# A change to a kernel

A Trainium2 kernel in raw Bass. Each change is traced through the code before it is run; then its result is given, and at the end why.

## The inputs

From the reference program:

~~~python
kernel_name = 'mk_conv_seq_d2_conv_nhwc256_r2_46553b'
~~~

The reference program's inputs, by name, type and shape:

~~~text
x: float32 [32, 56, 56, 128]
L0_conv_w1: float32 [1, 1, 128, 64]
L0_conv_g1: float32 [64]
L0_conv_b1: float32 [64]
L0_conv_m1: float32 [64]
L0_conv_v1: float32 [64]
L0_conv_w2: float32 [3, 3, 2, 64]
L0_conv_g2: float32 [64]
L0_conv_b2: float32 [64]
L0_conv_m2: float32 [64]
L0_conv_v2: float32 [64]
L0_conv_w3: float32 [1, 1, 64, 128]
L0_conv_g3: float32 [128]
L0_conv_b3: float32 [128]
L0_conv_m3: float32 [128]
L0_conv_v3: float32 [128]
L1_conv_norm1_w: float32 [128]
L1_conv_norm1_b: float32 [128]
L1_conv_qkv_w: float32 [384, 128]
L1_conv_proj_w: float32 [128, 128]
L1_conv_proj_b: float32 [128]
L1_conv_cpb_w1: float32 [256, 2]
L1_conv_cpb_b1: float32 [256]
L1_conv_cpb_w2: float32 [8, 256]
L1_conv_h_times: float32 []
L1_conv_pow_para: float32 []
L1_conv_ws_scalar: float32 []
L1_conv_ws_scalar2: float32 []
L1_conv_norm2_w: float32 [128]
L1_conv_norm2_b: float32 [128]
L1_conv_fc1_w: float32 [512, 128]
L1_conv_fc1_b: float32 [512]
L1_conv_fc2_w: float32 [128, 512]
L1_conv_fc2_b: float32 [128]
~~~

## The kernel

This version passes the check below. Parts that the changes do not touch are left out, as marked.

~~~python
import numpy as np
from collections import namedtuple
from contextlib import ExitStack
import concourse.bass as bass
from concourse import mybir
B, H, W, C = 32, 56, 56, 128
MID = 64
TAPS = 9
HEADS, D = 8, 16
WIN, SHIFT = 7, 3
N = WIN * WIN
STRIPS = H // WIN
WINS = W // WIN
PAIRS = WINS // 2
PT = 2 * N
ST = WINS * N
NS = B * STRIPS
QUADS = 4
QROWS = 64
HID = 4 * C
HC = HID // 128
REL = (2 * WIN - 1) ** 2
# ... lines 23 to 25 left out
ROWS = 8
CHUNKS = H // ROWS
CT = 2 * W
TILES = ROWS * W // CT
CHT = ROWS * W
HP = W + 2
BPAIRS = B // 2
LEAD = 5
MOVES = PAIRS + 1
# ... lines 35 to 40 left out
    img = np.zeros((H, W))
# ... lines 42 to 54 left out
    row = np.arange(PT) // N
# ... lines 56 to 63 left out
        self.fixed = isinstance(k, int)
        self.n = c if self.fixed else 2 * k + c
        self.u = c % 2
        self.half = c // 2 if self.fixed else k + c // 2
    def back(self, d):
        return Strip(self.k, self.c - d)
    def there(self):
        return not self.fixed or 0 <= self.c < NS
def wait(e, sem, value):
    if not isinstance(value, int) or value > 0:
        e.wait_ge(sem, value)
# ... lines 75 to 82 left out
def over_chunks(e, step, bias_steps):
    for c in range(CHUNKS + 2):
        step(0, c)
        bias_steps(c)
# ... lines 87 to 97 stand in the diff
    fp32r = mybir.dt.float32r
    ALU = mybir.AluOpType
    ACT = mybir.ActivationFunctionType
    AX = mybir.AxisListType
    ctx = ExitStack()
    with ctx:
        def sb(name, shape, dtype=fp32):
            return ctx.enter_context(nc.sbuf_tensor(name, shape, dtype))
# ... lines 106 to 111 stand in the diff
        vmask = sb("vmask_sb", [PT, HEADS, D])
# ... lines 113 to 121 stand in the diff
        b3 = sb("b3", [128, 4, C])
        b3_var, b3_rstd, b3_scale, b3_shift, b3_bias = [sb(f"b3_{i}", [128, C]) for i in range(5)]
        wqkv = sb("wqkv", [C, 3 * C])
# ... lines 125 to 136 stand in the diff
        par = sb("par", [2, 4])
# ... lines 138 to 140 left out
        t_prod, t_mag, t_sign, t_scaled, t_exp, t_pow, t_signed, tab = [sb(f"tab{i}", [2, REL]) for i in range(8)]
# ... lines 142 to 144 left out
        biasm = sb("biasm", [128, 2, QUADS, PAIRS, 2, N])
# ... lines 146 to 180 stand in the diff
        xct_ps = [sem(f"xct_ps{m}") for m in range(2)]
# ... lines 182 to 208 stand in the diff
        @block_.sync
        def _(sp):
            def conv_load_in(dst, src):
                CONV_LOADS.append(dst)
                sp.dma_start(dst, src).then_inc(conv_load, 16)
            def load(dst, src):
                LOADS.append(dst)
                sp.dma_start(dst, src).then_inc(wload, 16)
# ... lines 217 to 242 left out
                conv_load_in(w2raw[:, t, :], bass.AP(tensor=a["w2"].tensor, offset=t * 2 * MID,
                                                     ap=[[0, MID], [MID, 2], [1, MID]]))
# ... lines 245 to 249 left out
            load(vmask[:], a["vmask"].rearrange("p (h d) -> p h d", h=HEADS))
# ... lines 251 to 258 stand in the diff
            load(projb[:], everywhere("proj_b", PT))
# ... lines 260 to 302 left out
            def block(dram, img, r, c, nj):
                d = dram[img, bass.ds(r, WIN), c:c + nj, :]
                return d.rearrange("i j c -> j i c")
            def load_strip(img, s, u):
                n = STRIPS * img + s
                wait(sp, xn_sb, n - 1)
                wait(sp, res1_sb, n - 1)
                for p in range(PAIRS):
# ... lines 311 to 327 stand in the diff
                for s in range(STRIPS):
                    if s + LEAD < STRIPS:
# ... lines 330 to 344 stand in the diff
                    for i in range(CPB // 128):
                        mm = nc.tensor.matmul(bank[6][:, REL * i:REL * i + REL], cpbw1[:, 128 * i:128 * i + 128],
                                              tab[:], start=True, stop=True)
                    mm.then_inc(prep, 1)
# ... lines 349 to 365 left out
            def conv1(gp, c):
                n = CHUNKS * gp + c
                wait(pe, h1_sb, n)
                for m in range(2):
                    pe.wait_ge(xct_sb[m], n + 1)
                    mm = nc.tensor.matmul(bank[2][MID * m:MID * m + MID, 0:CHT], w1[:], xct[:, m, :],
                                          start=True, stop=True)
                mm.then_inc(conv1_ps, 1)
            def conv2(gp, c):
# ... lines 375 to 387 stand in the diff
                pe.wait_ge(h2_sb, n + 1)
                wait(pe, xc_summed, 2 * n)
                for m in range(2):
                    for t in range(TILES):
                        mm = nc.tensor.matmul(bank[4 + m][0:CT, C * t:C * t + C],
                                              h2[MID * m:MID * m + MID, c % 2, CT * t:CT * t + CT],
                                              w3[MID * m:MID * m + MID, :], start=True, stop=True)
                    mm.then_inc(conv3_ps[m], 1)
            def convs(gp, c):
# ... lines 397 to 403 left out
                    conv3(gp, c - 2)
# ... lines 405 to 410 stand in the diff
                for p in range(PAIRS):
                    mm = nc.tensor.transpose(ring[:, PT * p:PT * p + PT], src[:, p, :], ident[0:PT, 0:PT])
                mm.then_inc(full, 1)
            def values(t, j):
                wait(pe, b_out[j], b_before(t, 0))
# ... lines 416 to 424 left out
            def scores(t, r, i):
                pe.wait_ge(a_out, A_JOBS * t.n + 3)
                wait(pe, s_out, QUADS * (t.n - 1) + 2 * r + 2)
                for w in range(4 * i, 4 * i + 4):
                    p, v = divmod(w, 2)
                    for q in (2 * r, 2 * r + 1):
                        mm = nc.tensor.matmul(bank[q][QROWS * v:QROWS * v + QROWS, 2 * N * p:2 * N * p + 2 * N],
# ... lines 432 to 434 left out
                if i == 1:
# ... lines 436 to 489 stand in the diff
                if t3.there():
# ... lines 491 to 505 left out
                if t3.there():
                    hidden(t3, 3)
# ... lines 508 to 534 stand in the diff
            def step(name, *args, **kw):
                at(act, name)
                nc.scalar.activation(*args, **kw).then_inc(prep, 1)
# ... lines 538 to 556 left out
            act.wait_ge(prep, len(CONV_PREP))
            def xct_out(gp, c):
                n = CHUNKS * gp + c
                act.wait_ge(xct_ps[0], n + 1)
                wait(act, conv1_ps, n)
                nc.scalar.activation(xct[:, 0, :], bank[0][:, 0:CHT], ACT.Copy).then_inc(xct_sb[0], 1)
            def h1_out(gp, c):
                n = CHUNKS * gp + c
# ... lines 565 to 571 stand in the diff
                n = CHUNKS * gp + c
                act.wait_ge(conv2_ps, n + 1)
                wait(act, conv3_ps[1], n if c == 0 else CHUNKS * gp + max(c - 1, 0))
                nc.scalar.activation(h2[:, c % 2, :], bank[3][:, 0:CHT], ACT.Relu,
                                     scale=bn_scale[:, 1:2], bias=bn_bias[:, 1:2]).then_inc(h2_sb, 1)
# ... lines 577 to 599 left out
            def q_out(t):
                act.wait_ge(a_full, A_JOBS * t.n + 2)
                wait(act, s_full, 2 * t.n)
                nc.scalar.activation(qt[:, :, 0:N], RA[:, 0:ST].rearrange("c (w n) -> c w n", n=N),
                                     ACT.Copy).then_inc(a_out, 1)
            def k_out(t):
                act.wait_ge(a_full, A_JOBS * t.n + 3)
                for hh in range(2):
                    i = nc.scalar.activation(km[:, :, hh, :], RA[:, 0:ST].rearrange("c (w n) -> c w n", n=N),
                                             ACT.Identity, scale=headmask[:, hh:hh + 1])
# ... lines 610 to 640 stand in the diff
                    gelu(t3, 1)
# ... lines 642 to 647 left out
                if t1.there():
# ... lines 649 to 665 stand in the diff
            def step(name, f, *args, **kw):
# ... lines 667 to 683 stand in the diff
                    step("softplus", V.tensor_tensor, out=par_sp[:, 0:3], in0=par_pos[:, 0:3], in1=par_ln[:, 0:3],
# ... lines 685 to 688 left out
                    step("product", V.tensor_scalar, t_prod[:], coords[:], par_sp[:, 0:1], None, ALU.mult)
                if c == 4:
                    step("scaled", V.tensor_scalar, t_scaled[:], t_mag[:], par_sp[:, 1:2], 1e-6, ALU.mult, ALU.add)
                    step("exponent", V.tensor_copy, t_exp[:], sig[:].to_broadcast([2, REL]))
                if c == 5:
# ... lines 694 to 704 stand in the diff
                dve.wait_ge(xct_ps[1], n + 1)
                wait(dve, conv1_ps, n)
# ... lines 707 to 715 stand in the diff
                for m in range(2):
                    dve.wait_ge(conv3_ps[m], n + 1)
                    x_m = xc[:, c, m].rearrange("p t c -> p (t c)")
                    V.tensor_tensor(out=x_m, in0=bank[4 + m][0:CT, :], in1=x_m, op=ALU.add).then_inc(xc_summed, 1)
# ... lines 720 to 729 left out
            dve.wait_ge(tb_load, 16 * PT)
# ... lines 731 to 734 left out
            i.then_inc(biasm_done, 1)
# ... lines 736 to 748 stand in the diff
                        b = biasm[:, int(t.n % STRIPS == STRIPS - 1), q]
                    else:
                        b = biasm[:, bass.ds((t.half % (STRIPS // 2)) // (STRIPS // 2 - 1), 1), q]
# ... lines 752 to 801 stand in the diff
            def strips(t):
# ... lines 803 to 822 stand in the diff
                    x2_out(t1)
            over_strips(dve, strips)
        @block_.gpsimd
        def _(pool):
            P = nc.gpsimd
            def step(name, f, *args, **kw):
                at(pool, name)
                f(*args, **kw).then_inc(prep, 1)
            def tt(o, x, y_, op):
                return P.tensor_tensor(out=o, in0=x, in1=y_, op=op)
            step("half", P.memset, half[:], -0.5)
# ... lines 834 to 839 stand in the diff
                    ("b3", b3, b3_shift, b3_rstd, b3_scale, b3_bias, b3_var)):
# ... lines 841 to 846 left out
            def convs(gp, c):
                if c < CHUNKS:
# ... lines 849 to 851 left out
                    P.tensor_tensor(out=x_c, in0=x_c, in1=b3_bias[0:CT].unsqueeze(1).to_broadcast(
                        [CT, 2 * TILES, C]), op=ALU.add).then_inc(xc_biased, 1)
            def bias_steps(c):
                if c == 4:
                    step("power", tt, t_pow[:], t_scaled[:], t_exp[:], ALU.pow)
# ... lines 857 to 891 stand in the diff
                for r in range(2):
                    pool.wait_ge(max_done, 2 * t.n + r + 1)
                    s_r = sc[:, t.u, 2 * r:2 * r + 2].rearrange("p q k h m -> p (q k h) m")
# ... lines 895 to 910 stand in the diff
# ... lines 911 to 937 left out
~~~

## The check

Each version is built for the chip and then run in the instruction-level simulator with its race detector on. The run must end, and the outputs must be finite and agree with the reference within bounds. A version can fail by a data race, a semaphore race, a deadlock, NaN or inf, wrong values, a read of memory that it has not written, or a refusal by the build. The simulator fills memory that was never written with NaN and refuses most reads of bytes that still belong to an earlier tile.

## Change 1, to the kernel above

~~~diff
--- before.py
+++ after.py
@@ -87,11 +87,12 @@
     with e.Fori(1, BPAIRS) as gp:
         for c in range(CHUNKS + 2):
             step(gp, c)
-CONV_PREP = ["border", "half", "quarter", "relb_clear", "qt_clear",
+CONV_PREP = ["border", "half", "quarter", "relb_clear", "qt_clear", "st_clear",
              "bn_var", "bn_rstd", "bn_scale", "bn_shift", "bn_bias",
              "b3_var", "b3_rstd", "b3_scale", "b3_shift", "b3_bias", "w3", "w2", "w2_hi", "w2_lo"]
 BIAS_PREP = ["abs", "exp", "ln", "positive", "softplus", "denominator", "sigmoid", "recip", "product", "magnitude",
-             "sign", "scaled", "exponent", "power", "signed", "tab", "hidden_ps", "hidden", "table_ps", "table", "ones"]
+             "sign", "scaled", "exponent", "power", "signed", "tab", "hidden_ps", "hidden", "table_ps", "table",
+             "fc1_hi", "fc1_lo", "fc2_hi", "fc2_lo"]
 PREP = CONV_PREP + BIAS_PREP
 def program(nc, a, out):
     fp32 = mybir.dt.float32
@@ -106,6 +107,7 @@
         def sem(name):
             return ctx.enter_context(nc.semaphore(name))
         x1_dram = nc.dram_tensor("x1_scratch", (B, H + SHIFT, W, C), fp32, kind="Internal").ap()
+        wrap_dram = nc.dram_tensor("wrap_scratch", (B, WIN, W, C), fp32, kind="Internal").ap()
         tb_dram = nc.dram_tensor("tb_scratch", (HEADS, REL), fp32, kind="Internal").ap()
         ident = sb("ident_sb", [128, 128])
         headmask = sb("headmask_sb", [C, 2])
@@ -113,9 +115,6 @@
         winmask = sb("winmask_sb", [128, 2, PAIRS, N])
         groupmask = sb("groupmask_sb", [128, 2, MID])
         w1 = sb("w1_sb", [C, MID])
-        w2raw = sb("w2raw", [128, TAPS, MID])
-        w2 = sb("w2_sb", [128, TAPS, 2, MID])
-        w2_hi, w2_lo = [sb(f"w2_{i}", [128, TAPS, 2 * MID], fp32r) for i in ("hi", "lo")]
         w3 = sb("w3_sb", [128, C])
         bn = sb("bn", [128, 4, 2])
         bn_var, bn_rstd, bn_scale, bn_shift, bn_bias = [sb(f"bn_{i}", [128, 2]) for i in range(5)]
@@ -125,12 +124,12 @@
         wproj = sb("wproj", [C, C])
         projb = sb("projb", [PT, C])
         ln = sb("ln", [C, 4])
-        fc1 = sb("fc1", [C, HID])
         fc1b = sb("fc1b", [128, HC])
-        fc2 = sb("fc2", [128, HC, C])
         fc2b = sb("fc2b", [PT, C])
+        w2_parts, fc1_parts, fc2_parts = [[sb(f"{n}_{i}", shape, fp32r)[:] for i in ("hi", "lo")] for n, shape in (
+            ("w2", [128, TAPS, 2 * MID]), ("fc1", [C, HID]), ("fc2", [128, HC, C]))]
         half = sb("half", [128, C])
-        quarter = sb("quarter", [PT, PAIRS])
+        quarter = sb("quarter", [PT, 2, PAIRS])
         cpbw1 = sb("cpbw1", [2, CPB])
         cpbb1 = sb("cpbb1", [128, CPB // 128])
         cpbw2 = sb("cpbw2", [128, CPB // 128, HEADS])
@@ -146,35 +145,44 @@
         xc = sb("xc", [CT, CHUNKS, 2, TILES, C])
         xct = sb("xct", [C, 2, CHT])
         h1 = sb("h1", [128, 2, CHT])
-        h1_hi, h1_lo = [sb(f"h1_{i}", [128, HP, HP], fp32r) for i in ("hi", "lo")]
+        h1_parts = [sb(f"h1_{i}", [128, HP, HP], fp32r) for i in ("hi", "lo")]
         h2 = sb("h2", [128, 2, CHT])
         x1 = sb("x1", [PT, 2, PAIRS, C])
         xn = sb("xn", [PT, PAIRS, C])
         res1 = sb("res1", [PT, 2, PAIRS, C])
         res2 = sb("res2", [PT, 2, PAIRS, C])
-        st = [sb(f"stats{i}", [PT, PAIRS, 6]) for i in range(2)]
-        lnp = [sb(f"lnp{i}", [PT, 10, PAIRS]) for i in range(2)]
+        st = sb("st", [PT, 2, PAIRS, 6])
+        lnp = sb("lnp", [PT, 10, 2, PAIRS])
         xt = sb("xt", [C, WINS, 2, N])
         qt = sb("qt", [C, WINS, QROWS])
         km = sb("km", [C, WINS, 2, N])
-        vb = sb("vb", [PT, 2, WINS, HEADS, D + 1])
+        vb = sb("vb", [PT, 2, WINS, HEADS, D])
         sc = sb("sc", [128, 2, QUADS, PAIRS, 2, N])
         mx = sb("mx", [128, 2, 2, PAIRS, 2])
         pt = sb("pt", [PT, PAIRS, QUADS, 2 * QROWS])
-        rsum = sb("rsum", [128, PAIRS, HEADS])
-        on = sb("on", [128, PAIRS, C])
+        staging = sc[:].rearrange("p u q k h m -> p (u q k h m)")
+        w2raw, w2, fc1, fc2 = [staging[:, n0:n1] for n0, n1 in (
+            (0, TAPS * MID), (TAPS * MID, 3 * TAPS * MID),
+            (3 * TAPS * MID, 3 * TAPS * MID + HID), (3 * TAPS * MID + HID, 3 * TAPS * MID + 2 * HID))]
+        w2raw = w2raw.rearrange("p (t o) -> p t o", t=TAPS)
+        w2 = w2.rearrange("p (t o) -> p t o", t=TAPS)
+        fc2 = fc2.rearrange("p (c o) -> p c o", c=HC)
+        rsum, sums = [sb(i, [128, 2, 2, PAIRS, 2]) for i in ("rsum", "sums")]
         ot = sb("ot", [C, PAIRS, PT])
         x2 = sb("x2", [PT, PAIRS, C])
         z = sb("z", [PT, PAIRS, C])
         zt = sb("zt", [C, ST])
-        g = sb("g", [128, HC, ST])
+        zt_parts = [sb(f"zt_{i}", [C, ST], fp32r) for i in ("hi", "lo")]
+        g = sb("g", [128, 2, ST])
+        g_parts = [sb(f"g_{i}", [128, HC, ST], fp32r) for i in ("hi", "lo")]
+        yt = sb("yt", [C, ST])
         y = sb("y", [PT, 2, PAIRS, C])
         bank = [ctx.enter_context(nc.psum_tensor(f"bank{i}", [128, 512], fp32)) for i in range(8)]
         RA, RB, RC = bank[4], bank[5:7], bank[7]
         A_JOBS = 3
-        B_JOBS = 5
+        B_JOBS = 4
         SMALL = 6
-        C_JOBS = 6
+        C_JOBS = 5
         conv_load, wload, prep, tb_store, tb_load = sem("conv_load"), sem("wload"), sem("prep"), sem("tb_store"), sem("tb_load")
         xc_in = [sem(f"xc_in{c}") for c in range(CHUNKS)]
         xc_out = [sem(f"xc_out{c}") for c in range(CHUNKS)]
@@ -182,27 +190,27 @@
         xct_sb = [sem(f"xct_sb{m}") for m in range(2)]
         conv3_ps = [sem(f"conv3_ps{m}") for m in range(2)]
         xc_biased, xc_summed, xc_relu = sem("xc_biased"), sem("xc_summed"), sem("xc_relu")
-        h1_split = sem("h1_split")
+        h1_split, zt_split, g_split = sem("h1_split"), sem("zt_split"), sem("g_split")
         conv1_ps, h1_sb, conv2_ps, h2_sb = sem("conv1_ps"), sem("h1_sb"), sem("conv2_ps"), sem("h2_sb")
         biasm_done = sem("biasm_done")
         x1_in = [sem(f"x1_in{u}") for u in range(2)]
         y_out = [sem(f"y_out{u}") for u in range(2)]
+        wrapped = sem("wrapped")
         stats = [sem(f"stats_sem{i}") for i in range(2)]
-        small = [sem(f"small{i}") for i in range(2)]
+        small = sem("small")
         xn_sb, z_sb, res1_sb, res2_sb = sem("xn_sb"), sem("z_sb"), sem("res1_sb"), sem("res2_sb")
         a_full, a_out, c_full, c_out = sem("a_full"), sem("a_out"), sem("c_full"), sem("c_out")
+        hidden_full, hidden_out = sem("hidden_full"), sem("hidden_out")
         b_full = [sem(f"b_full{j}") for j in range(2)]
         b_out = [sem(f"b_out{j}") for j in range(2)]
         s_full, s_out, max_done, sub_done, exp_done = [sem(n) for n in
                                                        ("s_full", "s_out", "max_done", "sub_done", "exp_done")]
-        rsum_done = sem("rsum_done")
+        sums_done, rsum_done, divided = sem("sums_done"), sem("rsum_done"), sem("divided")
         CONV_LOADS, LOADS = [], []
         def b_before(t, job):
             if job == 0:
                 return B_JOBS * t.n - (B_JOBS - 1)
             return B_JOBS * t.n + job + (1 if t.back(-1).there() else 0)
-        def y_stored(u, n):
-            return 16 * MOVES * n + (16 * MOVES * (WIN - 1) * (n // (STRIPS // 2)) if u else 0)
         block_ = ctx.enter_context(nc.Block())
         def at(e, name):
             wait(e, prep, PREP.index(name))
@@ -251,8 +259,8 @@
             load(winmask[:].rearrange("p a k m -> p (a k m)"), a["winmask"])
             load(wqkv[:], a["qkv_wT"])
             load(wproj[:], a["proj_wT"])
-            load(fc1[:], a["fc1_wT"])
-            load(fc2[:], a["fc2_wT"].rearrange("(c p) n -> p c n", p=128))
+            load(fc1, a["fc1_wT"])
+            load(fc2, a["fc2_wT"].rearrange("(c p) n -> p c n", p=128))
             with nc.allow_non_contiguous_dma(reason="a few hundred elements, once"):
                 load(fc1b[:], a["fc1_b"].rearrange("(c p) -> p c", p=128))
                 load(cpbb1[:], a["cpb_b1"].rearrange("(c p) -> p c", p=128))
@@ -311,17 +319,19 @@
                     for c, j0, nj in columns(p):
                         sp.dma_start(x1[WIN * j0:WIN * (j0 + nj), u, p, :],
                                      block(x1_dram, img, WIN * s + SHIFT, c, nj)).then_inc(x1_in[u], 16)
-            def store_strip(img, s, u, last=False):
+            def store_strip(img, s, u):
                 sp.wait_ge(c_out, C_JOBS * (STRIPS * img + s + 1))
+                wraps = s == STRIPS - 1
+                dst, row = (wrap_dram, 0) if wraps else (out, WIN * s + SHIFT)
                 for p in range(PAIRS):
                     for c, j0, nj in columns(p):
-                        if not last:
-                            sp.dma_start(block(out, img, WIN * s + SHIFT, c, nj),
-                                         y[WIN * j0:WIN * (j0 + nj), u, p, :]).then_inc(y_out[u], 16)
-                            continue
-                        for i in range(WIN):
-                            rows = y[WIN * j0 + i:WIN * (j0 + nj - 1) + i + 1:WIN, u, p, :]
-                            sp.dma_start(out[img, (WIN * s + SHIFT + i) % H, c:c + nj, :], rows).then_inc(y_out[u], 16)
+                        sp.dma_start(block(dst, img, row, c, nj),
+                                     y[WIN * j0:WIN * (j0 + nj), u, p, :]).then_inc(y_out[u], 16)
+                if wraps:
+                    sp.wait_ge(y_out[u], 16 * MOVES * (STRIPS // 2) * (img + 1))
+                    below = WIN - SHIFT
+                    sp.dma_start(out[img, H - below:H], wrap_dram[img, 0:below]).then_inc(wrapped, 16)
+                    sp.dma_start(out[img, 0:SHIFT], wrap_dram[img, below:WIN]).then_inc(wrapped, 16)
             for s in range(LEAD):
                 load_strip(0, s, s % 2)
             with sp.Fori(0, B - 1) as img:
@@ -330,15 +340,21 @@
                         load_strip(img, s + LEAD, (s + LEAD) % 2)
                     else:
                         load_strip(img + 1, s + LEAD - STRIPS, (s + LEAD) % 2)
-                    store_strip(img, s, s % 2, s == STRIPS - 1)
+                    store_strip(img, s, s % 2)
             for s in range(STRIPS):
                 if s + LEAD < STRIPS:
                     load_strip(B - 1, s + LEAD, (s + LEAD) % 2)
-                store_strip(B - 1, s, s % 2, s == STRIPS - 1)
+                store_strip(B - 1, s, s % 2)
             for u in range(2):
-                sp.wait_ge(y_out[u], y_stored(u, NS // 2))
+                sp.wait_ge(y_out[u], 16 * MOVES * (NS // 2))
+            sp.wait_ge(wrapped, 32 * B)
         @block_.tensor
         def _(pe):
+            def product(dst, left, right, start=True, stop=True):
+                (l_hi, l_lo), (r_hi, r_lo) = left, right
+                nc.tensor.matmul(dst, l_hi, r_hi, start=start, stop=False)
+                nc.tensor.matmul(dst, l_hi, r_lo, start=False, stop=False)
+                return nc.tensor.matmul(dst, l_lo, r_hi, start=False, stop=stop)
             def bias_steps(c):
                 if c == 6:
                     at(pe, "hidden_ps")
@@ -375,13 +391,11 @@
                 n = CHUNKS * gp + c
                 pe.wait_ge(h1_split, n + (2 if c < CHUNKS - 1 else 1))
                 wait(pe, h2_sb, n)
-                parts = ((w2_hi, h1_hi), (w2_hi, h1_lo), (w2_lo, h1_hi))
                 for t in range(TAPS):
                     dy, dx = divmod(t, 3)
-                    for k, (w_part, h_part) in enumerate(parts):
-                        mm = nc.tensor.matmul(bank[3][:, 0:CHT], w_part[:, t],
-                                              h_part[:, ROWS * c + dy:ROWS * c + dy + ROWS, dx:dx + W],
-                                              start=t == 0 and k == 0, stop=t == TAPS - 1 and k == len(parts) - 1)
+                    mm = product(bank[3][:, 0:CHT], [w[:, t] for w in w2_parts],
+                                 [h[:, ROWS * c + dy:ROWS * c + dy + ROWS, dx:dx + W] for h in h1_parts],
+                                 t == 0, t == TAPS - 1)
                 mm.then_inc(conv2_ps, 1)
             def conv3(gp, c):
                 n = CHUNKS * gp + c
@@ -405,6 +419,7 @@
                 if 1 <= c <= CHUNKS:
                     conv2(gp, c - 1)
             over_chunks(pe, convs, bias_steps)
+            pe.wait_ge(prep, len(PREP))
             pe.wait_ge(h2_sb, CHUNKS * BPAIRS)
             pe.wait_ge(xc_summed, 2 * CHUNKS * BPAIRS)
             def to_channels(ring, src, full):
@@ -436,54 +451,64 @@
                     mm.then_inc(s_full, 1)
             def probs_t(t, j):
                 if j == 0:
-                    pe.wait_ge(exp_done, t.n + 1)
+                    pe.wait_ge(divided, 2 * t.n + 2)
                 wait(pe, b_out[j % 2], b_before(t, 1 + j // 2))
                 for q in range(QUADS):
                     mm = nc.tensor.transpose(RB[j % 2][0:PT, 128 * q:128 * q + 128],
                                              sc[:, t.u, q, j].rearrange("p h m -> p (h m)"), ident[:])
                 mm.then_inc(b_full[j % 2], 1)
             def attend(t, j):
-                for i in range(2):
-                    wait(pe, b_out[i], b_before(t, 3 if i == j or j == 1 else 2))
-                o = RB[j][:, 0:2 * HEADS * (D + 1)].rearrange("p (k q n) -> p k q n", k=2, q=QUADS)
-                for k in range(2):
-                    for v in range(2):
-                        w = 2 * (2 * j + k) + v
-                        for q in range(QUADS):
-                            mm = nc.tensor.matmul(o[QROWS * v:QROWS * v + QROWS, k, q],
-                                                  pt[:, 2 * j + k, q, QROWS * v:QROWS * v + QROWS],
-                                                  vb[:, t.u, w, 2 * q:2 * q + 2].rearrange("p h d -> p (h d)"),
-                                                  start=True, stop=True)
-                mm.then_inc(b_full[j], 1)
-            def attention_out(t):
+                wait(pe, b_out[0], b_before(t, 3))
+                wait(pe, b_out[1], b_before(t, 2 + j))
+                for w in range(4 * j, 4 * j + 4):
+                    p, v = divmod(w, 2)
+                    for q in range(QUADS):
+                        mm = nc.tensor.matmul(RB[0][32 * q:32 * q + 32, N * w:N * w + N],
+                                              vb[:, t.u, w, 2 * q:2 * q + 2].rearrange("p h d -> p (h d)"),
+                                              pt[:, p, q, QROWS * v:QROWS * v + N], start=True, stop=True)
+                if j == 1:
+                    mm.then_inc(b_full[0], 1)
+            def projection(t):
                 wait(pe, b_out[0], b_before(t, 4))
-                wait(pe, b_out[1], b_before(t, 4))
-                for p in range(PAIRS):
-                    mm = nc.tensor.transpose(RB[0][:, 128 * p:128 * p + 128], on[:, p, :], ident[:])
-                mm.then_inc(b_full[0], 1)
-            def projection(t):
-                wait(pe, b_out[0], b_before(t, 5))
                 for p in range(PAIRS):
                     mm = nc.tensor.matmul(RB[1][0:PT, C * p:C * p + C], ot[:, p, :], wproj[:],
                                           start=True, stop=True)
                 mm.then_inc(b_full[1], 1)
             def hidden(t, j):
-                wait(pe, c_out, C_JOBS * t.n + 1 + j)
-                nc.tensor.matmul(RC[:, 0:ST], fc1[:, 128 * j:128 * j + 128], zt[:],
-                                 start=True, stop=True).then_inc(c_full, 1)
-            def mlp_out(t, pairs):
-                wait(pe, c_out, C_JOBS * t.n + 5)
-                for p in pairs:
-                    for c in range(HC):
-                        mm = nc.tensor.matmul(RC[0:PT, C * p:C * p + C], g[:, c, PT * p:PT * p + PT],
-                                              fc2[:, c, :], start=c == 0, stop=c == HC - 1)
-                if PAIRS - 1 in pairs:
+                pe.wait_ge(zt_split, t.n + 1)
+                if j % 2 == 0:
+                    ring, full = RC, c_full
+                    wait(pe, c_out, C_JOBS * t.n + 1 + j // 2)
+                else:
+                    ring, full = RA, hidden_full
+                    ahead = min(t.n + 4, NS) if t.fixed else t.n + 4
+                    wait(pe, a_out, A_JOBS * ahead)
+                    wait(pe, hidden_out, 2 * t.n + j // 2)
+                product(ring[:, 0:ST], [w[:, 128 * j:128 * j + 128] for w in fc1_parts],
+                        [z[:] for z in zt_parts]).then_inc(full, 1)
+            def mlp_out(t, r):
+                pe.wait_ge(g_split, HC * t.n + 2 * r + 2)
+                wait(pe, c_out, C_JOBS * t.n + 3)
+                for c in (2 * r, 2 * r + 1):
+                    mm = product(RC[:, 0:ST], [w[:, c, :] for w in fc2_parts], [g_[:, c, :] for g_ in g_parts],
+                                 c == 0, c == HC - 1)
+                if r == 1:
                     mm.then_inc(c_full, 1)
+            def mlp_to_tokens(t):
+                pe.wait_ge(c_out, C_JOBS * t.n + 4)
+                for p in range(PAIRS):
+                    mm = nc.tensor.transpose(RC[0:PT, C * p:C * p + C], yt[:, PT * p:PT * p + PT], ident[:])
+                mm.then_inc(c_full, 1)
             def strips(t):
                 ahead, t1, t2, t3 = t.back(-1), t.back(1), t.back(2), t.back(3)
                 if t.there():
                     pe.wait_ge(a_out, A_JOBS * t.n + 1)
                     project(t, 0)
+                if t3.there():
+                    pe.wait_ge(z_sb, t3.n + 1)
+                    wait(pe, c_out, C_JOBS * t3.n)
+                    to_channels(RC, z, c_full)
+                if t.there():
                     values(t, 0)
                     project(t, 1)
                     values(t, 1)
@@ -508,27 +533,24 @@
                 if t1.there():
                     probs_t(t1, 2)
                     probs_t(t1, 3)
+                if t3.there():
+                    mlp_out(t3, 0)
+                if t1.there():
                     attend(t1, 0)
                 if t3.there():
-                    mlp_out(t3, (0, 1))
+                    mlp_out(t3, 1)
                 if t1.there():
                     attend(t1, 1)
-                if t3.there():
-                    mlp_out(t3, (2,))
-                if t1.there():
-                    attention_out(t1)
                 if ahead.there():
                     pe.wait_ge(xn_sb, ahead.n + 1)
                     wait(pe, a_out, A_JOBS * ahead.n)
+                    if t3.there():
+                        pe.wait_ge(hidden_out, 2 * t3.n + 2)
                     to_channels(RA, xn, a_full)
                 if t3.there():
-                    mlp_out(t3, (3,))
+                    mlp_to_tokens(t3)
                 if t1.there():
                     projection(t1)
-                if t2.there():
-                    pe.wait_ge(z_sb, t2.n + 1)
-                    wait(pe, c_out, C_JOBS * t2.n)
-                    to_channels(RC, z, c_full)
             over_strips(pe, strips)
         @block_.scalar
         def _(act):
@@ -565,7 +587,7 @@
                 act.wait_ge(conv1_ps, n + 1)
                 wait(act, h1_split, n - 1 if c else n)
                 ps, norm = bank[2][:, 0:CHT], {"scale": bn_scale[:, 0:1], "bias": bn_bias[:, 0:1]}
-                nc.scalar.activation(h1_hi[:, 1 + ROWS * c:1 + ROWS * c + ROWS, 1:1 + W],
+                nc.scalar.activation(h1_parts[0][:, 1 + ROWS * c:1 + ROWS * c + ROWS, 1:1 + W],
                                      ps.rearrange("p (r w) -> p r w", w=W), ACT.Relu, **norm)
                 nc.scalar.activation(h1[:, c % 2], ps, ACT.Relu, **norm).then_inc(h1_sb, 1)
             def h2_out(gp, c):
@@ -610,31 +632,39 @@
                 i.then_inc(a_out, 1)
             def zt_out(t):
                 act.wait_ge(c_full, C_JOBS * t.n + 1)
-                nc.scalar.activation(zt[:], RC[:, 0:ST], ACT.Identity, scale=ln[:, 2:3],
-                                     bias=ln[:, 3:4]).then_inc(c_out, 1)
+                for dst in (zt_parts[0], zt):
+                    i = nc.scalar.activation(dst[:], RC[:, 0:ST], ACT.Identity, scale=ln[:, 2:3], bias=ln[:, 3:4])
+                i.then_inc(c_out, 1)
             def gelu(t, j):
-                act.wait_ge(c_full, C_JOBS * t.n + 2 + j)
-                nc.scalar.activation(g[:, j, :], RC[:, 0:ST], ACT.Gelu, bias=fc1b[:, j:j + 1]).then_inc(c_out, 1)
+                ring, full, out_, n = ((RC, c_full, c_out, C_JOBS * t.n + 2 + j // 2) if j % 2 == 0 else
+                                       (RA, hidden_full, hidden_out, 2 * t.n + 1 + j // 2))
+                act.wait_ge(full, n)
+                wait(act, g_split, HC * t.n + j - 1)
+                for dst in (g_parts[0][:, j], g[:, j % 2]):
+                    i = nc.scalar.activation(dst, ring[:, 0:ST], ACT.Gelu, bias=fc1b[:, j:j + 1])
+                i.then_inc(out_, 1)
+            def yt_out(t):
+                act.wait_ge(c_full, C_JOBS * t.n + 4)
+                nc.scalar.activation(yt[:], RC[:, 0:ST], ACT.Copy).then_inc(c_out, 1)
             def pt_out(t, j):
                 act.wait_ge(b_full[j % 2], b_before(t, 1 + j // 2) + 1)
                 nc.scalar.activation(pt[:, j].rearrange("p q n -> p (q n)"), RB[j % 2][0:PT, :],
                                      ACT.Copy).then_inc(b_out[j % 2], 1)
             def ot_out(t):
-                act.wait_ge(b_full[0], b_before(t, 4) + 1)
-                wait(act, b_full[1], b_before(t, 4))
-                nc.scalar.activation(ot[:].rearrange("c p (v n) -> c (p v) n", v=2),
-                                     RB[0][:].rearrange("c (w n) -> c w n", n=64)[:, :, 0:N],
+                act.wait_ge(b_full[0], b_before(t, 3) + 1)
+                nc.scalar.activation(ot[:].rearrange("c p n -> c (p n)"), RB[0][:, 0:ST],
                                      ACT.Copy).then_inc(b_out[0], 1)
-            def exponentials(t):
-                for r in range(2):
-                    act.wait_ge(sub_done, 2 * t.n + r + 1)
-                    half_sc = sc[:, t.u, 2 * r:2 * r + 2].rearrange("p q k h m -> p (q k h m)")
-                    i = nc.scalar.activation(half_sc, half_sc, ACT.Exp)
-                i.then_inc(exp_done, 1)
+            def exponentials(t, r):
+                act.wait_ge(sub_done, 2 * t.n + r + 1)
+                half_sc = sc[:, t.u, 2 * r:2 * r + 2].rearrange("p q k h m -> p (q k h m)")
+                nc.scalar.activation(half_sc, half_sc, ACT.Exp).then_inc(exp_done, 1)
             def strips(t):
                 ahead, t1, t2, t3 = t.back(-1), t.back(1), t.back(2), t.back(3)
                 if t.there():
                     q_out(t)
+                if t3.there():
+                    zt_out(t3)
+                if t.there():
                     k_out(t)
                 if t3.there():
                     gelu(t3, 0)
@@ -649,17 +679,19 @@
                     pt_out(t1, 2)
                     pt_out(t1, 3)
                 if t.there():
-                    exponentials(t)
+                    exponentials(t, 0)
+                if t3.there():
+                    yt_out(t3)
                 if t1.there():
                     ot_out(t1)
                 if ahead.there():
                     xt_out(ahead)
-                if t2.there():
-                    zt_out(t2)
+                if t.there():
+                    exponentials(t, 1)
             over_strips(act, strips)
         def norm_stats(i, t, src):
             for p in range(PAIRS):
-                ins = nc.vector.bn_stats(st[i][:, p, :], src[:, p, :])
+                ins = nc.vector.bn_stats(st[:, i, p, :], src[:, p, :])
             ins.then_inc(stats[i], 1)
         @block_.vector
         def _(dve):
@@ -667,17 +699,22 @@
                 at(dve, name)
                 f(*args, **kw).then_inc(prep, 1)
             V = nc.vector
+            def rest(trailing, x, leading):
+                return V.tensor_tensor(out=trailing, in0=x, in1=leading.bitcast(fp32), op=ALU.subtract)
+            def split_weights(name, w, parts):
+                step(f"{name}_hi", V.tensor_copy, parts[0], w)
+                at(dve, f"{name}_lo")
+                rest(parts[1], w, parts[0]).then_inc(prep, 1)
             at(dve, "border")
-            V.memset(h1_hi[:].bitcast(fp32), 0.0)
-            V.memset(h1_lo[:].bitcast(fp32), 0.0).then_inc(prep, 1)
+            for h in h1_parts:
+                i = V.memset(h[:].bitcast(fp32), 0.0)
+            i.then_inc(prep, 1)
             at(dve, "w2")
             for t in range(TAPS):
-                i = V.tensor_tensor(out=w2[:, t], in0=w2raw[:, t].unsqueeze(1).to_broadcast([128, 2, MID]),
+                i = V.tensor_tensor(out=w2[:, t].rearrange("p (m o) -> p m o", m=2), in0=w2raw[:, t].unsqueeze(1).to_broadcast([128, 2, MID]),
                                     in1=groupmask[:], op=ALU.mult)
             i.then_inc(prep, 1)
-            w2_flat = w2[:].rearrange("p t m o -> p t (m o)")
-            step("w2_hi", V.tensor_copy, w2_hi[:], w2_flat)
-            step("w2_lo", V.tensor_tensor, out=w2_lo[:], in0=w2_flat, in1=w2_hi[:].bitcast(fp32), op=ALU.subtract)
+            split_weights("w2", w2, w2_parts)
             def bias_steps(c):
                 if c == 2:
                     step("positive", V.tensor_scalar, par_pos[:, 0:3], par[:, 0:3], 0.0, None, ALU.max)
@@ -694,11 +731,8 @@
                     step("signed", V.tensor_tensor, out=t_signed[:], in0=t_sign[:], in1=t_pow[:], op=ALU.mult)
                     step("tab", V.tensor_scalar, tab[:], t_signed[:], ws2_recip[:], None, ALU.mult)
                 if c == 8:
-                    at(dve, "ones")
-                    for u in range(2):
-                        i = V.tensor_copy(vb[:, u, :, :, D],
-                                          vmask[:, :, 0].unsqueeze(1).to_broadcast([PT, WINS, HEADS]))
-                    i.then_inc(prep, 1)
+                    split_weights("fc1", fc1, fc1_parts)
+                    split_weights("fc2", fc2, fc2_parts)
             dve.wait_ge(prep, len(CONV_PREP))
             def xct_out(gp, c):
                 n = CHUNKS * gp + c
@@ -707,9 +741,8 @@
                 V.tensor_copy(xct[:, 1, :], bank[1][:, 0:CHT]).then_inc(xct_sb[1], 1)
             def h1_rest(gp, c):
                 dve.wait_ge(h1_sb, CHUNKS * gp + c + 1)
-                rows, cols = slice(1 + ROWS * c, 1 + ROWS * c + ROWS), slice(1, 1 + W)
-                V.tensor_tensor(out=h1_lo[:, rows, cols], in0=h1[:, c % 2].rearrange("p (r w) -> p r w", w=W),
-                                in1=h1_hi[:, rows, cols].bitcast(fp32), op=ALU.subtract).then_inc(h1_split, 1)
+                hi, lo = [h[:, 1 + ROWS * c:1 + ROWS * c + ROWS, 1:1 + W] for h in h1_parts]
+                rest(lo, h1[:, c % 2].rearrange("p (r w) -> p r w", w=W), hi).then_inc(h1_split, 1)
             def sum_out(gp, c):
                 n = CHUNKS * gp + c
                 dve.wait_ge(xc_biased, n + 1)
@@ -736,13 +769,22 @@
             dve.wait_ge(biasm_done, 1)
             def v_out(t, j):
                 dve.wait_ge(b_full[j], b_before(t, 0) + 1 if t.c or not t.fixed else 1)
-                V.tensor_tensor(out=vb[:, t.u, 4 * j:4 * j + 4, :, 0:D],
+                V.tensor_tensor(out=vb[:, t.u, 4 * j:4 * j + 4],
                                 in0=RB[j][0:PT, :].rearrange("p (w h d) -> p w h d", w=4, h=HEADS),
                                 in1=vmask[:].unsqueeze(1).to_broadcast([PT, 4, HEADS, D]),
                                 op=ALU.mult).then_inc(b_out[j], 1)
-            def biased(t):
-                for q in range(QUADS):
-                    dve.wait_ge(s_full, 2 * t.n + q // 2 + 1)
+            def zt_rest(t):
+                dve.wait_ge(c_out, C_JOBS * t.n + 1)
+                rest(zt_parts[1][:], zt[:], zt_parts[0][:]).then_inc(zt_split, 1)
+            def g_rest(t, j):
+                if j % 2 == 0:
+                    dve.wait_ge(c_out, C_JOBS * t.n + 2 + j // 2)
+                else:
+                    dve.wait_ge(hidden_out, 2 * t.n + 1 + j // 2)
+                rest(g_parts[1][:, j], g[:, j % 2], g_parts[0][:, j]).then_inc(g_split, 1)
+            def biased(t, r):
+                dve.wait_ge(s_full, 2 * t.n + r + 1)
+                for q in (2 * r, 2 * r + 1):
                     if t.u == 0:
                         b = biasm[:, 0, q]
                     elif t.fixed:
@@ -752,50 +794,50 @@
                         b = b.rearrange("p o k h m -> p (o k) h m")
                     V.tensor_tensor(out=sc[:, t.u, q].rearrange("p k h m -> p (k h m)"), in0=bank[q][:, 0:ST],
                                     in1=b.rearrange("p k h m -> p (k h m)"), op=ALU.add).then_inc(s_out, 1)
-            def maxima(t):
-                wait(dve, sub_done, 2 * t.n)
-                for r in range(2):
-                    dve.wait_ge(s_out, QUADS * t.n + 2 * r + 2)
-                    V.reduce_max(mx[:, r].rearrange("p q k h -> p (q k h)"),
-                                 sc[:, t.u, 2 * r:2 * r + 2].rearrange("p q k h m -> p (q k h) m"),
-                                 AX.X).then_inc(max_done, 1)
-            def normalise(t, j):
-                dve.wait_ge(b_full[j], b_before(t, 3) + 1)
-                wait(dve, b_full[0], b_before(t.back(1), 5) if not (t.fixed and t.c == 0) else 0)
-                o = RB[j][:, 0:2 * HEADS * (D + 1)].rearrange("p (k h d) -> p k h d", k=2, h=HEADS)
-                V.reciprocal(rsum[:, 2 * j:2 * j + 2, :], o[:, :, :, D]).then_inc(rsum_done, 1)
-                dve.wait_ge(rsum_done, 2 * t.n + j + 1)
-                V.tensor_tensor(out=on[:, 2 * j:2 * j + 2, :].rearrange("p k (h d) -> p k h d", h=HEADS),
-                                in0=o[:, :, :, 0:D],
-                                in1=rsum[:, 2 * j:2 * j + 2, :].unsqueeze(3).to_broadcast([128, 2, HEADS, D]),
-                                op=ALU.mult).then_inc(b_out[j], 1)
+            def maxima(t, r):
+                wait(dve, sub_done, 2 * (t.n - 1) + r + 1)
+                dve.wait_ge(s_out, QUADS * t.n + 2 * r + 2)
+                V.reduce_max(mx[:, r].rearrange("p q k h -> p (q k h)"),
+                             sc[:, t.u, 2 * r:2 * r + 2].rearrange("p q k h m -> p (q k h) m"),
+                             AX.X).then_inc(max_done, 1)
+            def row_sums(t, r):
+                dve.wait_ge(exp_done, 2 * t.n + r + 1)
+                wait(dve, divided, 2 * (t.n - 1) + r + 1)
+                V.reduce_sum(sums[:, r].rearrange("p q k h -> p (q k h)"),
+                             sc[:, t.u, 2 * r:2 * r + 2].rearrange("p q k h m -> p (q k h) m"),
+                             AX.X).then_inc(sums_done, 1)
+                dve.wait_ge(sums_done, 2 * t.n + r + 1)
+                V.reciprocal(rsum[:, r].rearrange("p q k h -> p (q k h)"),
+                             sums[:, r].rearrange("p q k h -> p (q k h)")).then_inc(rsum_done, 1)
             def x1_stats(t):
                 dve.wait_ge(x1_in[t.u], 16 * MOVES * (t.half + 1))
-                wait(dve, small[0], SMALL * t.n)
+                wait(dve, small, SMALL * t.n)
                 norm_stats(0, t, x1[:, t.u])
-            def norm(i, t, src, dst, done):
-                dve.wait_ge(small[i], SMALL * t.n + SMALL)
+            def norm(i, round_, src, dst, done):
+                dve.wait_ge(small, SMALL * round_ + SMALL)
                 for p in range(PAIRS):
-                    ins = V.tensor_scalar(dst[:, p, :], src[:, p, :], lnp[i][:, 8, p:p + 1], lnp[i][:, 9, p:p + 1],
+                    ins = V.tensor_scalar(dst[:, p, :], src[:, p, :], lnp[:, 8, i, p:p + 1], lnp[:, 9, i, p:p + 1],
                                           ALU.mult, ALU.add)
                 ins.then_inc(done, 1)
             def x1_norm(t):
                 wait(dve, a_full, A_JOBS * (t.n - 1) + 1)
-                norm(0, t, x1[:, t.u], xn, xn_sb)
+                norm(0, t.n, x1[:, t.u], xn, xn_sb)
             def x2_norm(t):
                 wait(dve, c_full, C_JOBS * (t.n - 1) + 1)
-                norm(1, t, x2, z, z_sb)
+                norm(1, t.n + 3, x2, z, z_sb)
             def x2_out(t):
-                dve.wait_ge(b_full[1], b_before(t, 4) + 1)
+                dve.wait_ge(b_full[1], b_before(t, 3) + 1)
                 dve.wait_ge(res1_sb, t.n + 1)
                 wait(dve, res2_sb, t.n)
+                wait(dve, z_sb, t.n)
                 V.tensor_tensor(out=x2[:].rearrange("p k c -> p (k c)"), in0=RB[1][0:PT, :],
                                 in1=res1[:, t.u].rearrange("p k c -> p (k c)"), op=ALU.add).then_inc(b_out[1], 1)
-                dve.wait_ge(b_out[1], b_before(t, 5))
+                dve.wait_ge(b_out[1], b_before(t, 4))
+                dve.wait_ge(small, SMALL * (t.n + 3))
                 norm_stats(1, t, x2)
             def y_sum(t):
-                dve.wait_ge(c_full, C_JOBS * t.n + 6)
-                wait(dve, y_out[t.u], y_stored(t.u, t.half))
+                dve.wait_ge(c_full, C_JOBS * t.n + 5)
+                wait(dve, y_out[t.u], 16 * MOVES * t.half)
                 dve.wait_ge(res2_sb, t.n + 1)
                 V.tensor_tensor(out=y[:, t.u].rearrange("p k c -> p (k c)"), in0=RC[0:PT, :],
                                 in1=res2[:, t.u].rearrange("p k c -> p (k c)"), op=ALU.add).then_inc(c_out, 1)
@@ -803,20 +845,36 @@
                 ahead, t1, t2, t3 = t.back(-1), t.back(1), t.back(2), t.back(3)
                 if t.there():
                     v_out(t, 0)
+                if t3.there():
+                    zt_rest(t3)
+                if t.there():
+                    v_out(t, 1)
+                if t1.there():
+                    row_sums(t1, 1)
                 if ahead.there():
                     x1_stats(ahead)
                 if t.there():
-                    v_out(t, 1)
+                    biased(t, 0)
+                if t3.there():
+                    g_rest(t3, 0)
+                if t.there():
+                    maxima(t, 0)
+                if t3.there():
+                    g_rest(t3, 1)
+                if t.there():
+                    biased(t, 1)
+                if t3.there():
+                    g_rest(t3, 2)
+                if t.there():
+                    maxima(t, 1)
+                if t3.there():
+                    g_rest(t3, 3)
                 if t2.there():
                     x2_norm(t2)
                 if ahead.there():
                     x1_norm(ahead)
                 if t.there():
-                    biased(t)
-                    maxima(t)
-                if t1.there():
-                    normalise(t1, 0)
-                    normalise(t1, 1)
+                    row_sums(t, 0)
                 if t3.there():
                     y_sum(t3)
                 if t1.there():
@@ -834,6 +892,7 @@
             step("quarter", P.memset, quarter[:], 0.25)
             step("relb_clear", P.memset, relb[:], 0.0)
             step("qt_clear", P.memset, qt[:], 0.0)
+            step("st_clear", P.memset, st[:], 0.0)
             pool.wait_ge(conv_load, 16 * len(CONV_LOADS))
             for n, v, shift_, rstd_, scale_, bias_, q in (
                     ("bn", bn, bn_shift, bn_rstd, bn_scale, bn_bias, bn_var),
@@ -857,35 +916,41 @@
             pool.wait_ge(prep, len(CONV_PREP))
             over_chunks(pool, convs, bias_steps)
             pool.wait_ge(prep, len(PREP))
-            def factors(i, t, x):
-                _, mean_e, dev_e, _, mean_o, dev_o = [st[i][:, :, k] for k in range(6)]
-                sum_, dif, dev, dif2, dev_eps, dif4, var, negm, rstd, shift = [lnp[i][:, k] for k in range(10)]
-                pool.wait_ge(stats[i], t.n + 1)
+            def factors(t):
+                ahead, t2, before = t.back(-1), t.back(2), SMALL * (t.n + 1)
+                _, mean_e, dev_e, _, mean_o, dev_o = [st[:, :, :, k] for k in range(6)]
+                sum_, dif, dev, dif2, dev_eps, dif4, var, negm, rstd, shift = [lnp[:, k] for k in range(10)]
+                half_ = half[0:PT, 0:2 * PAIRS].rearrange("p (i k) -> p i k", i=2)
+                if ahead.there():
+                    pool.wait_ge(stats[0], ahead.n + 1)
+                if t2.there():
+                    pool.wait_ge(stats[1], t2.n + 1)
                 tt(sum_, mean_e, mean_o, ALU.add)
                 tt(dif, mean_e, mean_o, ALU.subtract)
-                tt(dev, dev_e, dev_o, ALU.add).then_inc(small[i], 1)
-                pool.wait_ge(small[i], SMALL * t.n + 1)
+                tt(dev, dev_e, dev_o, ALU.add).then_inc(small, 1)
+                pool.wait_ge(small, before + 1)
                 tt(dif2, dif, dif, ALU.mult)
                 P.tensor_scalar(dev_eps, dev, 1.0 / C, LN_EPS, ALU.mult, ALU.add)
-                tt(negm, sum_, half[0:PT, 0:PAIRS], ALU.mult).then_inc(small[i], 1)
-                pool.wait_ge(small[i], SMALL * t.n + 2)
-                tt(dif4, dif2, quarter[:], ALU.mult).then_inc(small[i], 1)
-                pool.wait_ge(small[i], SMALL * t.n + 3)
-                tt(var, dif4, dev_eps, ALU.add).then_inc(small[i], 1)
-                pool.wait_ge(small[i], SMALL * t.n + 4)
-                wait(pool, x, t.n)
-                tt(rstd, var, half[0:PT, 0:PAIRS], ALU.pow).then_inc(small[i], 1)
-                pool.wait_ge(small[i], SMALL * t.n + 5)
-                tt(shift, negm, rstd, ALU.mult).then_inc(small[i], 1)
+                tt(negm, sum_, half_, ALU.mult).then_inc(small, 1)
+                pool.wait_ge(small, before + 2)
+                tt(dif4, dif2, quarter[:], ALU.mult).then_inc(small, 1)
+                pool.wait_ge(small, before + 3)
+                tt(var, dif4, dev_eps, ALU.add).then_inc(small, 1)
+                pool.wait_ge(small, before + 4)
+                wait(pool, xn_sb, min(ahead.n, NS) if ahead.fixed else ahead.n)
+                wait(pool, z_sb, t2.n)
+                tt(rstd, var, half_, ALU.pow).then_inc(small, 1)
+                pool.wait_ge(small, before + 5)
+                tt(shift, negm, rstd, ALU.mult).then_inc(small, 1)
             def add_bias(res, src, bias, done):
                 P.tensor_tensor(out=res, in0=src, in1=bias[:].unsqueeze(1).to_broadcast([PT, PAIRS, C]),
                                 op=ALU.add).then_inc(done, 1)
             def residual1(t):
                 pool.wait_ge(stats[0], t.n + 1)
-                wait(pool, b_out[1], b_before(t.back(2), 5) if t.back(2).there() else 0)
+                wait(pool, b_out[1], b_before(t.back(2), 4) if t.back(2).there() else 0)
                 add_bias(res1[:, t.u], x1[:, t.u], projb, res1_sb)
             def residual2(t):
-                pool.wait_ge(b_out[1], b_before(t, 5))
+                pool.wait_ge(b_out[1], b_before(t, 4))
                 wait(pool, c_out, C_JOBS * (t.n - 1))
                 add_bias(res2[:, t.u], x2[:], fc2b, res2_sb)
             def subtract(t):
@@ -895,16 +960,23 @@
                     m_r = mx[:, r].rearrange("p q k h -> p (q k h)").unsqueeze(2)
                     P.tensor_tensor(out=s_r, in0=s_r, in1=m_r.to_broadcast([128, 2 * HEADS, N]),
                                     op=ALU.subtract).then_inc(sub_done, 1)
+            def divide(t):
+                for r in range(2):
+                    pool.wait_ge(rsum_done, 2 * t.n + r + 1)
+                    p_r = sc[:, t.u, 2 * r:2 * r + 2].rearrange("p q k h m -> p (q k h) m")
+                    r_r = rsum[:, r].rearrange("p q k h -> p (q k h)").unsqueeze(2)
+                    P.tensor_tensor(out=p_r, in0=p_r, in1=r_r.to_broadcast([128, 2 * HEADS, N]),
+                                    op=ALU.mult).then_inc(divided, 1)
             def strips(t):
-                ahead, t2 = t.back(-1), t.back(2)
-                if t2.there():
-                    factors(1, t2, z_sb)
-                if ahead.there():
-                    factors(0, ahead, xn_sb)
+                ahead, t1, t2 = t.back(-1), t.back(1), t.back(2)
+                if t1.there():
+                    divide(t1)
+                if ahead.there() or t2.there():
+                    factors(t)
+                if t.there():
+                    subtract(t)
                 if t2.there():
                     residual2(t2)
-                if t.there():
-                    subtract(t)
                 if ahead.there():
                     residual1(ahead)
             over_strips(pool, strips)
~~~

### Trace

1. The diff in order.
 - Prep lists: `st_clear` is added, `ones` removed, and four fc split steps appended.
 - DRAM: `wrap_scratch` is added. SBUF: `w2raw`, `w2`, `fc1`, `fc2` become slices of `sc`; fp32r pairs appear for fc1, fc2, zt and g; `yt` and `sums` are added; `on` is removed; `vb` loses its ones column; `st` and `lnp` are merged.
 - Counts: B_JOBS 5→4, C_JOBS 6→5. New semaphores are `zt_split`, `g_split`, `wrapped`, `hidden_full`, `hidden_out`, `sums_done`, `divided`, and one `small`.
 - SP: the last strip of an image goes through DRAM scratch.
 - PE: `product` of three matmuls; `attend` writes channel-major into bank 5; odd `hidden` uses RA (bank 4); `mlp_to_tokens` is added; the z transposes move.
 - ACT: hi/plain pairs, `yt_out`, split exponentials.
 - DVE: rests, row sums, reordered strip. Pool: `divide`, joint `factors`.

2. Does staging fit in `sc`, and who writes it? `sc` has 2·4·4·2·49 = 3136 elements. The slices end at 576, 1728, 2240 and 2752. Sizes are 9×64, 9×128, 512 and 4×128, as before. The DMAs write fc1/fc2 in columns disjoint from w2. `split_weights("fc1", ...)` runs at c == 8, late in the prep chain; the wload wait is in left-out lines, and table inputs share that semaphore. The first `biased` write follows `s_full`, which follows `pe.wait_ge(prep, len(PREP))`. Staging is dead by then. Each `_lo` waits for its `_hi` through `at`.

3. Space. Removed: 2304+4608+4096+512+128+2048+3136 ≈ 16.8 KB per partition. Added: 8192+256+3136+12544+1568 ≈ 25.7 KB. The visible tensors come to roughly 200 KB, against about 208 KiB usable according to the Trainium skill's SBUF page. Some declarations are left out, so the total cannot be formed; a small risk remains.

4. B counts. Bank 5 jobs are values, pt0, pt2, attend = 4. Bank 6 jobs are values, pt1, pt3, projection = 4. For n=0, `b_before(t,1)` = 0+1+1 = 2, namely values 0 and values 1. For n=10 it is 42 = 40+2. For the last strip, 255, job 3 gives 1020+3+1 = 1024, its `t.back(-1)` being absent only if 256 is not there; then the value is 1023 = 4·255 + values, pt, pt. The counts agree.

5. `attend(t,0)` reads pt 0 and 1. `b_out[0] ≥ b_before(t,3)` covers pt0 and frees bank 5 after pt2, and `b_out[1] ≥ b_before(t,2)` covers pt1. `attend(t,1)` adds pt3. Outputs lie at partitions 32q and columns 49w, ending at 392. Channel 32q+16h+d and token 98p+49v+n match `ot`. Each product is start/stop on its own, so clearing bits of the quadrant hurts no sum. Is `ot` overwritten under projection(t-1), now that the `b_full[1]` wait is gone? `attend` waited on `b_out[1]`, which includes x2_out(t-1), which waited for that projection. Closed.

6. Softmax. The ones column is replaced by sums over m for each (q,k,h), matching mask rows per head parity. `row_sums(t,r)` waits `exp_done ≥ 2n+r+1` and `divided ≥ 2(n-1)+r+1`; for n=0 these are 1,2 and nothing. The reciprocal waits `sums_done`. Pool multiplies, and PE waits `divided ≥ 2n+2` before transposing. Padding query rows are in every 64-row score write, `qt` being cleared, so their sums are finite and positive. `biased(t)` reuses `sc[t.u]` after `s_full(t)`, behind the transposes of t-2 on PE; the skill states matmuls complete in program order. Closed.

7. C and hidden counts. `c_full`: z transpose 1, hidden0 2, hidden2 3, mlp 4, tokens 5. `c_out`: zt 1, gelu0 2, gelu2 3, yt 4, y_sum 5. Hidden1 and hidden3 give `hidden_full` 2n+1 and 2n+2. RA is entered after `a_out ≥ 3(t3.n+4)`, which is k_out of the current strip; for t3=0, that is 12 with strip 3 current. xn transposes wait `hidden_out ≥ 2·t3.n+2`. No bank 4 overlap.
 `gelu(j)` waits `g_split ≥ 4n+j-1`: j=2 wants 4n+1, the rest of j=0 in the same `g` slot. j=0 wants 4n-1, the rest of the prior j=2. The `g_parts` from the prior strip are free because `c_full` for hidden0 follows its mlp on PE. The mlp group in RC stays open between r=0 and r=1, and only `attend` in bank 5 intervenes. Start is set at c=0 alone. Closed.

8. Joint `factors`. Iteration n is round n+1. First round, n=-1: before=0, x1_norm(0) waits 6. At t2=0 (n=2), before=18, and x2_norm waits 6·3+6=24. x2_out(t1) waits 6·(t1.n+3), the finish of the current round, before rewriting `st[:,1]`. At n=256 and 257 t2 still exists, so rounds continue; at 258 none is needed. Early rounds read `st[:,1]` unwritten? `st_clear` wrote zeros, and variance is then eps, with finite pow. Rewriting lnp 8 and 9 follows `xn_sb` and `z_sb` waits. Half and quarter views are both [98,2,4].

9. Deadlock. DVE x1_stats precedes biased, so Pool factors can finish after divide. Divide needs row_sums(t1,1), which needs exponentials(t1,1) at the end of ACT's previous iteration; that needs only subtract of the previous iteration. row_sums(t,0) needs exponentials(t,0), after pt_out(t1,3), fed by PE transposes. y_sum needs tokens, yt_out, then mlp_out with all four g_rests, earlier on DVE. PE's xn transposes need x1_norm, also before y_sum. x2_out needs residual2, which Pool issues before residual1, the one waiting for x2_out. No cycle in printed lines; the scores/hidden interleaving is partly left out.

10. Shared semaphores. `c_out` is raised by ACT then DVE, yet each job is gated by PE on the former count (`pe.wait_ge(c_out, C_JOBS * t.n + 4)`, then `C_JOBS * t3.n`). `b_out[0]` is serialised likewise by values and probs. No wait can be met by another increment.

11. Wrap store. For s=7, u=1, five DMAs write rows 0..6 of `wrap_dram[img]`. The wait is 16·5·4·(img+1): 320 for img 0, exactly all odd strips so far, the last being 10240 = 16·5·128. Only then do the two copies read it: rows 0:4 to out 52:56 and 4:7 to out 0:3. This matches 49+3=52. The Trainium skill's DMA page requires the full semaphore before a dependent DMA, which is kept. `wrapped` ends at 32·32=1024. y reuse waits 80·half: 0, 80, up to 80·127, and later stores cannot start before that y_sum. LEAD loads still precede the store that could block them.

12. Operand legality. hi/lo operands are written as fp32r by ACT or DVE and read as pairs; output 392 fp32 fits one bank. Pool touches only SBUF. Token transposes are [128,98] into [98,128] per pair, ending at column 512. `rest` reads hi through `bitcast(fp32)` as the conv path did.

13. Weighing: no fault was met. The riskiest new access is odd `hidden` writing RA while q/k/xt jobs use it, closed by `wait(pe, a_out, A_JOBS * ahead)` and `pe.wait_ge(hidden_out, 2 * t3.n + 2)`. Residual risk lies in SBUF total and left-out interleaving. The forecast is a pass.

Verdict before the run: it passes the check (chance of passing: 82 in 100).

### Result

The version passed the check.

## Why change 1 passed

A near version failed with a data race:

~~~text
RaceCondition: Single-core race (core 0)
WRITE(x2) without proper synchronization with prior op READ(x2) which is DVE instruction #9426, but this WRITE is only synchronized with DVE instructions through #9425.
Prior Instruction I-5076 : DVE TensorScalarPtr wait:S[small]>=1548 out=[dt.float32@z_set:[[512, 98], [1, 128]]] in=[dt.float32@x2_set:[[512, 98], [1, 128]], dt.float32@lnp_set+68:[[80, 98], [1, 1]], dt.float32@lnp_set+76:[[80, 98], [1, 1]]] op0=AluOpType.mult reverse0=False op1=AluOpType.add reverse1=False apply_transpose=False is_tensor_scalar_addr=False is_scalar_tensor_tensor=False is_tensor_tensor_scan=False negate_second_output=False 
[cut]
~~~

From that version to this one:

~~~diff
--- before.py
+++ after.py
@@ -803,9 +803,9 @@
             def row_sums(t, r):
                 dve.wait_ge(exp_done, 2 * t.n + r + 1)
+                wait(dve, divided, 2 * (t.n - 1) + r + 1)
                 V.reduce_sum(sums[:, r].rearrange("p q k h -> p (q k h)"),
                              sc[:, t.u, 2 * r:2 * r + 2].rearrange("p q k h m -> p (q k h) m"),
                              AX.X).then_inc(sums_done, 1)
                 dve.wait_ge(sums_done, 2 * t.n + r + 1)
-                wait(dve, divided, 2 * (t.n - 1) + r + 1)
                 V.reciprocal(rsum[:, r].rearrange("p q k h -> p (q k h)"),
                              sums[:, r].rearrange("p q k h -> p (q k h)")).then_inc(rsum_done, 1)
@@ -830,4 +830,5 @@
                 dve.wait_ge(res1_sb, t.n + 1)
                 wait(dve, res2_sb, t.n)
+                wait(dve, z_sb, t.n)
                 V.tensor_tensor(out=x2[:].rearrange("p k c -> p (k c)"), in0=RB[1][0:PT, :],
                                 in1=res1[:, t.u].rearrange("p k c -> p (k c)"), op=ALU.add).then_inc(b_out[1], 1)
@@ -973,8 +974,8 @@
                 if ahead.there() or t2.there():
                     factors(t)
+                if t.there():
+                    subtract(t)
                 if t2.there():
                     residual2(t2)
-                if t.there():
-                    subtract(t)
                 if ahead.there():
                     residual1(ahead)
~~~

The easy place to break is the single `x2` buffer. On DVE, `x2_norm(t2)` reads it and `x2_out(t1)` then overwrites it in the same strip step. The new `wait(dve, z_sb, t.n)` orders them, because the last pair of each `x2_norm` raises `z_sb`.

The near version lacks that line. Its message names a DVE read of `x2` waiting for `small>=1548`. Since 1548 = 6·(254+3)+6, this is `x2_norm` of strip 254. Offsets `lnp_set+68` and `+76` are rows 8 and 9, i=1, p=0. The message does not name the write's strip. In the printed code only `x2_out` writes `x2`, and the only write after that read is `x2_out` of strip 255, at step 256. The other two hunks do not touch this pair: at step 256 `row_sums(t1, 1)` comes before `x2_norm` on DVE, and `subtract(t)` does not run.

In earlier steps another wait covered the read. `row_sums(t, 0)` follows `x2_norm` on DVE and waits on its own `sums_done`. Also, while `ahead` exists, PE waits `xn_sb` before `projection`. At step 256 both `t` and `ahead` are absent. `res2_sb`, `res1_sb` and `b_full[1]` do not cover that read, and PE waits only for `z_sb` 254. With the line, strip 255 waits for 255, which strip 254's norm supplies.

The rule comes from the message: on DVE, a write after a read of the same bytes needs a wait or an explicit drain. The skill's Vector page warns only of same-engine read-after-write; the effect of this overwrite on a chip is not run.

The trace in hindsight. The forecast was right, but no step tested the overwrite of `x2` against the same engine's read. Step 8 treated `st` and `lnp` reuse and left out `wait(dve, z_sb, t.n)`; step 13 named RA as riskiest instead. Step 9 says exponentials(t1,1) "needs only subtract of the previous iteration". It is also queued on ACT behind `yt_out`, `ot_out` and `xt_out`, with their waits; no cycle follows. Step 4 first gives 1024 for job 3 of strip 255. Strip 256 is never there, so the value is 1023, as its last clause says. Step 3's "roughly 200 KB" for the visible tensors holds on a recount, at about 199,000 bytes per partition, but the left-out declarations are not in it. Left-out lines stood behind step 2's load wait and step 9's PE interleaving. The pass settles that the build accepts the size, and that this run neither deadlocks nor reads wrong values.

To carry over. When a single buffer is read and later overwritten on one DVE queue and strip work is reordered, check the last, draining steps, where waits belonging to absent strips vanish, for a direct wait on the reader's semaphore.
